# A change to a kernel

A Trainium2 kernel in raw Bass. Each change is traced through the code before it is run; then its result is given, and at the end why.

## The inputs

From the reference program:

~~~python
kernel_name = 'mk_vit_tower_d1_tok_img512_r4_ed41d7'
~~~

The reference program's inputs, by name, type and shape:

~~~text
x: float32 [64, 2, 104, 104]
L0_tok_gamma: float32 [10, 104, 104]
L0_tok_beta: float32 [10, 104, 104]
L0_tok_W: float32 [128, 10, 8, 8]
L0_tok_b: float32 [128]
L0_attn_Wqkv: float32 [1536, 128]
L0_attn_Wout: float32 [128, 512]
L0_attn_bout: float32 [128]
L0_attn_proj: float32 [64, 64]
L0_ffn_Wg: float32 [128, 8]
L0_ffn_W: float32 [8, 128, 512]
L0_ffn_V: float32 [8, 128, 512]
L0_ffn_W2: float32 [8, 512, 128]
~~~

## The kernel

This version passes the check below. Parts that the changes do not touch are left out, as marked.

~~~python
from contextlib import ExitStack
import numpy as np
import concourse.bass as bass
from concourse import mybir
F32 = mybir.dt.float32
F32R = mybir.dt.float32r
U32 = mybir.dt.uint32
I32 = mybir.dt.int32
ALU = mybir.AluOpType
ACT = mybir.ActivationFunctionType
AX_X = mybir.AxisListType.X
B, C, S = 64, 2, 104
PATCH, HALF = 8, 4
NP1 = S // PATCH
NP2 = NP1 + 1
TOK = NP1 * NP1
D = 128
HEADS, DH, NF = 8, 64, 64
F, E = 512, 8
NTOK = B * TOK
GI = 8
NG = B // GI
R0, R1 = GI * NP1, GI * NP2
NPAIR = B // 2
PT = 2 * TOK
NCH, HEAD = 3, 128
TAIL = TOK - HEAD
COLS, ROWS = divmod(HEAD, NP1)
PLACES = [run for i in range(2) for run in (
    (i, 0, i, 0, COLS, 0, NP1), (i, COLS * NP1, i, COLS, 1, 0, ROWS),
    (2, 64 * i, i, COLS, 1, ROWS, NP1 - ROWS), (2, 64 * i + NP1 - ROWS, i, COLS + 1, NP1 - COLS - 1, 0, NP1))]
QW = 2 * HEAD + 64 + TAIL + 1
NTRASH = 4 * 128
SUMS = 32
PART = TOK // 2 + 2
FIRST = [0, TOK // 2]
NSTAT = 5 * C * S * S
TT = 256
CAP = NTOK + TT
TILES_E = -(-NTOK // TT)
NT = (2 * NTOK) // TT + E
RW = D + 2
QS = DH ** -0.5
_SEGS = dict(ident=128, sel44=R1, sel0=R1, wab=2, mhalf=4, e127=HEADS * HEADS, iota8=8, iotacap=8,
# ... lines 45 to 50 left out
NCONST = _o
NKEPT = SEG["selr"][0]
NEARLY = SEG["e127"][0]
def constants():
    c = np.zeros((128, NCONST), np.float32)
    def seg(k):
        return c[:, SEG[k][0]:SEG[k][1]]
# ... lines 58 to 86 left out
def at_least(eng, sem, value):
    if not (isinstance(value, int) and value <= 0):
        eng.wait_ge(sem, value)
def wait_alone(eng, met, *waits):
    waits = [(q, v if isinstance(v, int) else eng.to_reg(v)) for q, v in waits]
    eng.wait_ge(*met)
    for q, v in waits:
        at_least(eng, q, v)
def build(nc, x, gamma, beta, convw, convb, wqkv, wout, bout, proj, wg, ffw, ffv, ffw2, const, out):
    with ExitStack() as ctx:
        cst = ctx.enter_context(nc.sbuf_tensor("cst", [128, NKEPT], F32))
        counts = ctx.enter_context(nc.sbuf_tensor("counts", [128, E], F32))
        table = ctx.enter_context(nc.sbuf_tensor("table", [1, NT, 3], I32))
        wv_all = ctx.enter_context(nc.sbuf_tensor("wv_all", [128, E, 2, F], F32))
        sorted_rows = nc.dram_tensor("sorted_rows", [E * CAP + TT + NTRASH, RW], F32, kind="Internal").ap()
        bank = [ctx.enter_context(nc.psum_tensor(f"bank{i}", [128, 512], F32)) for i in range(8)]
        tokens(nc, x, gamma, beta, convw, convb, wqkv, wout, bout, proj, wg, ffw, ffv, ffw2, const, out, cst, counts, table,
               wv_all, sorted_rows, bank)
def tokens(nc, x, gamma, beta, convw, convb, wqkv, wout, bout, proj, wg, ffw, ffv, ffw2, const, out, cst, counts, table,
               wv_all, sorted_rows, bank):
    with ExitStack() as ctx:
        def sb(name, shape, dt=F32):
            return ctx.enter_context(nc.sbuf_tensor(name, shape, dt))
        def sem(name):
            return ctx.enter_context(nc.semaphore(name))
        def K(k):
            return cst[:, SEG[k][0]:SEG[k][1]]
# ... lines 114 to 133 left out
        taken = [0]
        def piece(width, rows=128):
            taken[0] += width
            return attn[0:rows, taken[0] - width:taken[0]]
        qf = piece(8 * PT).rearrange("p (s j t) -> p s j t", s=2, j=4)
        kf = piece(NCH * HEADS * NF).rearrange("p (c n) -> p c n", c=NCH)
        gT = piece(2 * HEADS * NF).rearrange("p (i n) -> p i n", i=2)
        mm = piece(16 * (D + SUMS)).rearrange("p (s i j n) -> p s i j n", s=2, i=2, j=4)
        h2 = piece(2 * NCH * D).rearrange("p (s c n) -> p s c n", s=2, c=NCH)
        braw = attn[0:5 * NP1, 0:C * PATCH * S].rearrange("p (c k x) -> p c k x", c=C, k=PATCH)
        dsum = sb("dsum", [128, PART])
# ... lines 145 to 160 left out
        esum = sb("esum", [128, NCH])
        esum_silu = sb("esum_silu", [128, NCH])
        pick = sb("pick", [128, 2, NCH, E])
        both = sb("both", [128, NCH, E], F32R)
        before = sb("before", [128, NCH + 1, E], F32R)
        whole_numbers = sb("whole_numbers", [128, 2, 128], F32R)
        slots = sb("slots", [128, NCH, E])
        pslot = sb("pslot", [128, 2, NCH, E])
        slotf = sb("slotf", [128, 2, NCH])
        sloti = sb("sloti", [128, 2, 2, NCH], U32)
        tokid = sb("tokid", [128, NCH])
        endf = sb("endf", [1, E])
        ends = sb("ends", [1, E], I32)
        edges = sb("edges", [R1, C * PATCH, 2, HALF])
        edge_out = sb("edge_out", [R1, C * PATCH, 2, HALF])
        imgeps = sb("imgeps", [R1, 2])
        imgshift = sb("imgshift", [R1, 2])
        with ExitStack() as images:
            def sb_image(name, shape):
                return images.enter_context(nc.sbuf_tensor(name, shape, F32))
            patches = sb_image("patches", [128, 2, 5, GI, TOK])
            raw0 = sb_image("raw0", [R0, C, PATCH, S])
            raw44 = sb_image("raw44", [R1, C, PATCH, S])
            nrm0 = sb_image("nrm0", [R0, NP1, D])
            nrm44 = sb_image("nrm44", [R1, NP2, D])
            gam = sb_image("gam", [128, 5, NP1, NP1])
        taken[0] = 0
        has = piece(E * TILES_E, 1).rearrange("p (e n) -> p e n", e=E)
        tiles = piece(E, 1)
        upto = piece(E * E, 1).rearrange("p (e n) -> p e n", e=E)
        cum = piece(E, 1)
        past = piece(NT * E, 1).rearrange("p (t e) -> p t e", t=NT)
        pastn = piece(NT * E, 1).rearrange("p (t e) -> p t e", t=NT)
        owner, first_tile, inner, base, row, full, alike = [piece(NT, 1) for _ in range(7)]
        big = patches[:].rearrange("p s g b t -> p (s g b t)")
        graw = big[0:5 * NP1, 0:C * PATCH * S].rearrange("p (c k x) -> p c k x", c=C, k=PATCH)
        patched = [wv_all[0:5 * NP1].rearrange("p e m f -> p (e m f)")[:, C * PATCH * S * t:C * PATCH * S * (t + 1)]
                   .rearrange("p (x n) -> p x n", x=NP1) for t in range(2)]
        HALVES = [(0, 7), (7, NP1)]
        S_ = {}
        def s(name):
            if name not in S_:
                S_[name] = sem(name)
            return S_[name]
        o = 5 * C * PATCH * S
        wc_raw = big[:, o:o + 640].rearrange("p (g k) -> p g k", g=5)
        wo_raw = big[:, o + 640:o + 1152].rearrange("p (j e) -> p j e", j=4)
        pj_raw = big[0:NF, o + 1152:o + 1280].rearrange("p (t d) -> p t d", t=2)
        pjT = big[:, o + 1280:o + 1408]
        woT = big[:, o + 1408:o + 2432].rearrange("p (j h n) -> p j h n", j=4, h=2)
        bT = big[:, o + 2432:o + 3277].rearrange("p (g x y) -> p g x y", g=5, y=NP1)
        selr = big[:, o + 3789:o + 4301]
        wv_c = big[:, o + 3277:o + 3789].rearrange("p (j d) -> p j d", j=4)
        qkv_raw = xrow_all[:, 0:12 * D].rearrange("p (t j d) -> p t j d", t=3, j=4)
        zeros = xrow_all[:, 12 * D:12 * D + 384]
        def tails(columns):
            return columns[:, 2 * HEAD:].rearrange("p (i t) -> p i t", i=2)[:, :, 0:TAIL]
        def heads(columns):
            return columns[:, 0:2 * HEAD].rearrange("p (i t) -> p i t", i=2)
        def by_image(columns):
            return columns.rearrange("p (i t) -> p i t", i=2)
        image_sum = bank[0][0:R1, 0:4]
        h2_rows = bank[2][:, 0:NCH * (D + E)].rearrange("p (c n) -> p c n", c=NCH)
        ranks = bank[2][:, 0:(NCH + 1) * E]
        met = (s("const_in"), 16)
        expert_sync, expert_tensor, expert_scalar, expert_vector, expert_gpsimd = experts(
            nc, ctx, s, met, ffw2, out, K, ident, table, wv_all, sorted_rows, bank)
        block = ctx.enter_context(nc.Block())
        def steps(eng, step):
            def group(g, first=False, fr=True, par=0):
                for k in range(4):
                    step(4 * g + k, k, g, par, True, not (first and k < 1), not (first and k < 2),
                         not (first and k < 3), fr)
            group(0, first=True)
            for g in range(1, NG - 1):
                group(g, par=g % 2)
            group(NG - 1, fr=False, par=1)
            for k in range(3):
                step(NPAIR + k, k, NG, 0, False, k < 1, k < 2, True, False)
        def pairs(n):
            return min(n, NPAIR) if isinstance(n, int) else n
        def pairs4(n):
            return 4 * pairs(n)
        PIECES = [[(1, 0, 4)], [(0, 0, 4)], [(1, 4, 4)], [(1, 12, 2), (0, 12, 1)], [(0, 4, 4)], [(0, 8, 4)], [(1, 8, 4)]]
        NPIECE = len(PIECES)
        TURN = {1: [None, None, 0, 1], 2: [None, None, 2, 3], 3: [4, 5, 6, None]}
        NRAW, NRAW0 = GI + 2, GI
        setup_met = (s("const_in"), 16)
        def load_rows(eng, g):
            for b in range(GI):
                img = x[bass.ds(GI * g + b, 1)].rearrange("b c y x -> (b c) y x")
                eng.dma_start(raw0[NP1 * b:NP1 * (b + 1)], img.rearrange("c (y k) x -> y c k x", k=PATCH)
                              ).then_inc(s("raw0_in"), 16)
        def load_inner(eng, g, images_):
            for b in images_:
                img = x[bass.ds(GI * g + b, 1)].rearrange("b c y x -> (b c) y x")
                eng.dma_start(raw44[NP2 * b + 1:NP2 * b + NP1], img[:, HALF:S - HALF].rearrange("c (y k) x -> y c k x", k=PATCH)
                              ).then_inc(s("raw_in"), 16)
        def load_map(eng, raw, src, done):
            for q in range(5):
                eng.dma_start(raw[NP1 * q:NP1 * (q + 1)], src[C * q:C * q + C].rearrange("c (y k) x -> y c k x", k=PATCH)
                              ).then_inc(done, 16)
        def load_edges(eng, g):
            imgs = x[bass.ds(GI * g, GI)]
            for p0, k0, y0 in ((0, HALF, 0), (NP1, 0, S - HALF)):
                eng.dma_start(raw44[p0:R1:NP2, :, k0:k0 + HALF], imgs[:, :, y0:y0 + HALF]).then_inc(s("raw_in"), 16)
        pad = K("padrow").rearrange("p (a n) -> p a n", a=2)
        def pad_ends(eng, of_experts):
            for e in of_experts:
                r = eng.value_load(ends[0:1, e:e + 1], min_val=e * CAP, max_val=e * CAP + NTOK)
                eng.dma_start(sorted_rows[bass.ds(r, TT)].rearrange("(a p) n -> p a n", a=2), pad).then_inc(s("pads_out"), 16)
        @block.sync
        def _(sp):
# ... lines 274 to 291 left out
            def load_group(g):
                at_least(sp, s("norm_done"), 3 * g)
                load_rows(sp, g)
                load_inner(sp, g, range(GI))
                load_edges(sp, g)
# ... lines 297 to 326 left out
            for q in range(2):
                sp.wait_ge(s(f"h2_out{q}"), NPAIR // 2 * 16 * len(PLACES))
            sp.wait_ge(s("table_ready"), 2)
            first = [expert_sync(sp, "row_number", t) for t in range(2)]
            sp.wait_ge(s("pads_out"), 16 * (1 + E))
# ... lines 332 to 336 left out
            def image_stats(G):
                pe.wait_ge(s("part_ready"), G + 1)
                at_least(pe, s("front_evac"), NPIECE * G)
                pe.matmul(image_sum[:, 0:2], K("sel44")[0:R1], part[:, 0:2], start=True, stop=True)
                pe.matmul(image_sum[:, 2:4], K("sel0")[0:R1], part[:, 0:2], start=True, stop=True
                          ).then_inc(s("imgstat_done"), 1)
# ... lines 343 to 355 left out
            def turn_maps(o_, t, half):
                for px in range(*HALVES[half]):
                    at = 5 * NP1 * (px - HALVES[half][0])
                    q = pe.transpose(o_[:, at:at + 5 * NP1], patched[t][:, px], ident[0:5 * NP1, 0:5 * NP1])
                return q
# ... lines 361 to 367 left out
            def front(f):
                front_piece(0, f, (0, 7)[f % 2], 1)
# ... lines 370 to 391 left out
            def query_key_weights():
                pe.wait_ge(s("qkv_in"), 16)
                pe.wait_ge(s("pj_copied"), 2)
                for t in range(2):
                    for j in range(4):
                        mm_ = pe.matmul(bank[4 + t][:, 128 * j:128 * j + 128], qkv_raw[:, t, j], pjT, start=True, stop=True)
                    mm_.then_inc(s("qk_mm"), 1)
            def turn_output_weights():
                pe.wait_ge(s("wo_in"), 16)
                for j in range(4):
                    mm_ = pe.transpose(bank[6][:, 128 * j:128 * j + 128], wo_raw[:, j], ident)
                mm_.then_inc(s("wo_mm"), 1)
            def output_weights():
                pe.wait_ge(s("wo_copied"), 2)
                pe.wait_ge(s("wv_centred"), 1)
                for jj in range(2):
                    for j in range(2 * jj, 2 * jj + 2):
                        mm_ = pe.matmul(bank[6 + jj][:, 256 * (j % 2):256 * (j % 2) + 256], wv_c[:, j],
                                        woT[:, j].rearrange("p h n -> p (h n)"), start=True, stop=True)
                    mm_.then_inc(s("vo_mm"), 1)
            def gate_mean():
                pe.wait_ge(s("wg_in"), 16)
                pe.wait_ge(s("kept_in"), 16)
                pe.matmul(bank[2][:, 384:384 + E], ones, wg_sb[:], start=True, stop=True).then_inc(s("gate_mean"), 1)
# ... lines 416 to 418 left out
                def front(i):
                    if fr and k in TURN and TURN[k][i] is not None:
                        front_piece(g + 1, TURN[k][i])
                def broadcast(j):
                    pe.matmul(bank[(7, 1)[j % 2]][:, 0:PT + 2], pick_head[:, j], rparts[0:104].rearrange("p i t -> p (i t)"),
                              start=True, stop=True).then_inc(s("bc_done"), 1)
                def k_tokens(j):
                    products(bank[4 + j % 2][:, :], lambda a_: xT[:, pb, a_, 128 * j:128 * j + 128], lambda a_: wkp[:, a_]
                             ).then_inc(s("k_mm"), 1)
                def q_feature(j):
                    products(bank[4 + j % 2][:, 0:QW], lambda a_: wqp[:, a_, 128 * j:128 * j + 128],
                             lambda a_: xT[:, pb, a_, 0:QW]).then_inc(s("q_mm"), 1)
                def idle_products(count):
                    for _ in range(count):
                        pe.matmul(bank[0][:, 0:256], ident, cst[:, 0:256], start=True, stop=True)
                def rank():
                    pe.wait_ge(s("before_step"), NCH * (md + 1))
                    if a:
                        pe.wait_ge(s("ln1_x"), n + 1)
                    else:
                        pe.wait_ge(s("h2_copied"), n - 2)
                        pe.wait_ge(s("logit_read"), n - 2)
                    pe.matmul(ranks[:, :], whole_numbers[:, 0], before[:].rearrange("p c e -> p (c e)"), start=True, stop=False)
                    pe.matmul(ranks[:, 0:NCH * E], whole_numbers[:, 1], both[:].rearrange("p c e -> p (c e)"), start=False, stop=True
                              ).then_inc(s("rank_done"), 1)
# ... lines 444 to 569 left out
            def products(o_, left, right):
                pe.matmul(o_, left(0), right(0), start=True, stop=False)
                pe.matmul(o_, left(0), right(1), start=False, stop=False)
                return pe.matmul(o_, left(1), right(0), start=False, stop=True)
            def transpose_tokens(src, done):
                for ch in range(NCH):
                    t = pe.transpose(bank[3][:, 128 * ch:128 * ch + 128], src(ch), ident)
                t.then_inc(done, 1)
            def chunk(columns, ch):
                return columns[:, 128 * ch:128 * ch + 128]
            def context_head(p, i):
                pe.matmul(bank[(6, 1)[i]][:, :], xtok[:, p, i], kf[:, i], start=True, stop=False)
            def context_tails(p):
                for i in range(2):
                    r = slice(64 * i, 64 * i + TAIL)
                    t = pe.matmul(bank[(6, 1)[i]][:, :], xtok[r, p, 2], kf[r, 2], start=False, stop=True)
                    t.then_inc(s("g_done"), 1)
            def context_out(i, jj):
                o_ = bank[(6, 1)[jj]]
                for h in range(4 * jj, 4 * jj + 4):
                    col = (h // 2 % 2) * (D + HEADS)
                    t = pe.matmul(o_[64 * (h % 2):64 * (h % 2) + 64, col:col + D + HEADS], gT[:, i, NF * h:NF * h + NF],
                                  wvo[:, h], start=True, stop=True)
                t.then_inc(s("m_done"), 1)
# ... lines 594 to 598 left out
        def _(ve):
# ... lines 600 to 611 left out
            ve.wait_ge(s("raw_in"), 16 * NRAW)
            ve.tensor_reduce(colsum[:, 0:1], raw44[:].rearrange("p c k x -> p (c k x)"), AX_X, ALU.add).then_inc(s("colsum_ready"), 1)
            ve.wait_ge(s("edges_ready"), 2)
            ve.tensor_reduce(colsum[:, 1:2], edges[:].rearrange("p r e x -> p (r e x)"), AX_X, ALU.add).then_inc(s("colsum_ready"), 1)
            def image_parts(G):
                ve.wait_ge(s("colsum_ready"), 4 * (G + 1))
                sums = colsum[:].rearrange("p (s e) -> p e s", e=2)
                ve.tensor_scalar(part[:, 2:4], sums[:, 0], K("wab")[0:R1, 0:1], None, ALU.mult).then_inc(s("part_a"), 1)
                ve.wait_ge(s("part_a"), G + 1)
                at_least(ve, s("imgstat_done"), G)
                ve.scalar_tensor_tensor(out=part[:, 0:2], in0=sums[:, 1], scalar=K("wab")[0:R1, 1:2], in1=part[:, 2:4],
                                        op0=ALU.mult, op1=ALU.add).then_inc(s("part_ready"), 1)
            def image_var(G):
                ve.wait_ge(s("imgstat_done"), G + 1)
                ve.tensor_copy(imgstat[:], image_sum[:, :].rearrange("p (l s) -> p l s", l=2)).then_inc(s("imgstat_read"), 1)
                ve.wait_ge(s("imgstat_read"), G + 1)
                ve.tensor_tensor(imgtmp[:], imgstat[:, :, 0], imgstat[:, :, 0], ALU.mult).then_inc(s("mean_squared"), 1)
                ve.wait_ge(s("mean_squared"), G + 1)
                ve.tensor_tensor(imgvar[:], imgstat[:, :, 1], imgtmp[:], ALU.subtract).then_inc(s("imgvar_ready"), 1)
            def image_shift(G):
                ve.wait_ge(s("imgrstd_ready"), G + 1)
                ve.scalar_tensor_tensor(out=imgshift[:], in0=imgstat[:, :, 0], scalar=-1.0, in1=imgrstd[:],
                                        op0=ALU.mult, op1=ALU.mult).then_inc(s("imgshift_ready"), 1)
                ve.wait_ge(s("imgshift_ready"), G + 1)
                for at, lo in ((0, 0), (NP2 - 1, HALF)):
                    ve.tensor_copy(nrm44[:, at].rearrange("p (k i) -> p k i", i=PATCH)[:, :, lo:lo + HALF],
                                   imgshift[:, 0:1].unsqueeze(2).to_broadcast([R1, C * PATCH, HALF])).then_inc(s("pads_normal"), 1)
            ve.wait_ge(s("const_in"), 16)
            image_parts(0)
# ... lines 641 to 670 left out
            def norm_stats(src, which, m, stat, agg):
                for ch in range(NCH):
                    ve.bn_stats(bns[:, which, ch], src(ch)).then_inc(stat, 1)
                wait_alone(ve, setup_met, (stat, NCH * m + NCH))
                for ch in range(NCH):
                    ve.bn_aggr(mv[:, which, ch], bns[:, which, ch]).then_inc(agg, 1)
# ... lines 677 to 679 left out
            ve.wait_ge(s("convb_in"), 16)
            ve.tensor_scalar(cbeta[:], bank[2][:, 0:TOK], convb_sb[:, 0:1], None, ALU.add).then_inc(s("cbeta_ready"), 1)
            ve.wait_ge(s("cbeta_ready"), 1)
            ve.wait_ge(s("qkv_in"), 16)
# ... lines 684 to 686 left out
            def query_key_weights():
                for t, scale in ((0, QS), (1, 1.0)):
                    ve.wait_ge(s("qk_high"), t + 1)
                    hi, lo = ((wqp, wkp)[t][:, a_] for a_ in range(2))
                    ve.scalar_tensor_tensor(out=lo, in0=bank[4 + t][:, :], scalar=scale, in1=hi.bitcast(F32),
                                            op0=ALU.mult, op1=ALU.subtract).then_inc(s("qk_low"), 1)
            def late_weights():
                ve.tensor_copy(ident_gate[:, 0:D], ident)
                ve.wait_ge(s("kept_in"), 16)
                for which, square in enumerate((ones, tri)):
                    ve.tensor_copy(whole_numbers[:, which], square).then_inc(s("rank_squares"), 1)
                ve.tensor_copy(wvo[:, :, D:], K("e127").rearrange("p (h g) -> p h g", h=HEADS)).then_inc(s("wvo_ready"), 1)
                ve.wait_ge(s("sel_in"), 16)
                ve.tensor_copy(pick_head[:], selr[0:104].rearrange("p (j f) -> p j f", j=4)).then_inc(s("pick_copied"), 1)
                ve.wait_ge(s("gate_mean"), 1)
                ve.scalar_tensor_tensor(out=ident_gate[:, D:], in0=bank[2][:, 384:384 + E], scalar=-1.0 / D, in1=wg_sb[:],
                                        op0=ALU.mult, op1=ALU.add).then_inc(s("gate_centred"), 1)
                ve.wait_ge(s("bout_in"), 16)
            def step(n, k, g, par, a, b, c, d, fr):
# ... lines 706 to 708 left out
                def front(i):
                    if fr and k in TURN and TURN[k][i] is not None:
                        if TURN[k][i] == 0:
                            at_least(ve, s("conv_done"), 4 * g)
                        front_piece(g + 1, TURN[k][i], 1 - par)
                def normalise(j):
                    ve.wait_ge(s("bc_done"), 4 * mc + j + 1)
                    q = qf[:, pc, j].rearrange("p (i t) -> p i t", i=2)
                    ve.tensor_tensor(q, q, bank[(7, 1)[j % 2]][:, 0:PT + 2].rearrange("p (i t) -> p i t", i=2)[:, :, 0:TOK],
                                     ALU.mult).then_inc(s("qn_done"), 1)
                def scaled_gaps():
                    ve.wait_ge(s("ln2_rstd"), md + 1)
                    ve.tensor_tensor(gaps[:], gap[:], rstd[:, 1], ALU.mult).then_inc(s("gap_ready"), 1)
                def normal_rows():
                    at_least(ve, s(f"scattered{pd}"), 96 * half(-3))
                    for ch in range(NCH):
                        t = ve.tensor_scalar(xrow[:, pd, 0, ch, 0:D], h2[:, pd, ch], mv[:, 1, ch, 0:1],
                                             rstd[:, 1, ch:ch + 1], ALU.subtract, ALU.mult)
                    t.then_inc(s("ln2_x"), 1)
                if n > NPAIR:
                    choose(md)
                if c:
                    ve.wait_ge(s("d8_done"), mc + 1)
                    ve.tensor_scalar(dsum[:], bank[7][:, 0:PART], 1e-6, None, ALU.add).then_inc(s("dsum_ready"), 1)
                    ve.wait_ge(s("dsum_ready"), mc + 1)
                    ve.reciprocal(rden[:], dsum[:]).then_inc(s("rden_whole"), 1)
                    ve.wait_ge(s("rden_whole"), mc + 1)
                    def high(u, i):
                        at = 64 * u + 32 * i
                        return rparts[at:at + 32, i, FIRST[u]:(FIRST[1], TOK + 1)[u]]
                    def whole(u, i):
                        at = 64 * u + 32 * i
                        return rden[at:at + 32, 0:(FIRST[1], PART)[u]]
# ... lines 742 to 792 left out
                if a:
                    ve.wait_ge(s("xt_done"), n + 1)
                    ve.memset(xtok[:, pc, :, D - 1:D], 1.0).then_inc(s("x_ones"), 1)
                    ve.wait_ge(s("xT_high"), n + 1)
                    ve.tensor_tensor(xT[:, pc, 1], bank[3][:, 0:NCH * 128], xT[:, pc, 0].bitcast(F32), ALU.subtract
                                     ).then_inc(s("xT_low"), 1)
                if n == 0:
# ... lines 800 to 803 left out
                if c:
                    ve.wait_ge(s("out_done"), mc + 1)
                    for part, tok in ((heads, slice(0, HEAD)), (tails, slice(HEAD, TOK))):
                        t = ve.scalar_tensor_tensor(out=part(h1T[:, (k + 2) % 4]), in0=by_image(bank[7][:, 0:PT])[:, :, tok],
                                                    scalar=bout_sb[:, 0:1], in1=part(h1T[:, (k + 2) % 4]), op0=ALU.add, op1=ALU.add)
                    t.then_inc(s("attn_added"), 1)
                if fr and k == 0 and n > 0:
# ... lines 811 to 821 left out
            def best(m):
                ve.tensor_copy(logit[:], h2_rows[:, :, D:]).then_inc(s("logit_read"), 1)
                wait_alone(ve, setup_met, (s("logit_read"), m + 1))
                for ch in range(NCH):
                    ve.max(top[:, ch], logit[:, ch]).then_inc(s("top_ready"), 1)
                ve.wait_ge(s("top_ready"), NCH * m + NCH)
                ve.tensor_tensor(gap[:], top[:, :, 1], top[:, :, 0], ALU.subtract).then_inc(s("gap_whole"), 1)
                ve.wait_ge(s("gap_whole"), m + 1)
            def choose(m):
# ... lines 831 to 833 left out
                ve.wait_ge(s("topi_ready"), m + 1)
                ve.tensor_tensor(topf[:], topi[:, :, 0:2], K("dup").rearrange("p (c j) -> p c j", c=NCH), ALU.add
                                 ).then_inc(s("topf_ready"), 1)
                ve.wait_ge(s("topf_ready"), m + 1)
                for j in range(2):
                    t = ve.tensor_tensor(pick[:, j], K("iota8").unsqueeze(1).to_broadcast([128, NCH, E]),
                                         topf[:, :, j:j + 1].to_broadcast([128, NCH, E]), ALU.is_equal)
                t.then_inc(s("pick_ready"), 1)
                ve.wait_ge(s("pick_ready"), m + 1)
                ve.tensor_tensor(both[:], pick[:, 0], pick[:, 1], ALU.add).then_inc(s("both_ready"), 1)
                ve.wait_ge(s("both_ready"), m + 1)
                for ch in range(NCH):
                    ve.tensor_tensor(before[:, ch + 1], before[:, ch].bitcast(F32), both[:, ch].bitcast(F32), ALU.add
                                     ).then_inc(s("before_step"), 1)
                    if ch < NCH - 1:
                        ve.wait_ge(s("before_step"), NCH * m + ch + 1)
                ve.wait_ge(s("before_step"), NCH * m + NCH)
            def place(m, p, scattered):
                ve.wait_ge(s("egap_ready"), m + 1)
                at_least(ve, s(f"scattered{p}"), scattered)
                ve.tensor_scalar(esum[:], egap[:], 1.0, None, ALU.add).then_inc(s("esum_ready"), 1)
                ve.wait_ge(s("esum_ready"), m + 1)
                ve.reciprocal(xrow[:, p, 0, :, D], esum[:]).then_inc(s("w0_ready"), 1)
                ve.wait_ge(s("w0_ready"), m + 1)
                ve.tensor_tensor(xrow[:, p, 1, :, D], egap[:], xrow[:, p, 0, :, D], ALU.mult).then_inc(s("w1_ready"), 1)
                ve.wait_ge(s("rank_done"), m + 1)
                rank = ranks[:, :].rearrange("p (c e) -> p c e", c=NCH + 1)
                ve.tensor_tensor(slots[:], rank[:, 0:NCH], K("iotacap").unsqueeze(1).to_broadcast([128, NCH, E]), ALU.add
                                 ).then_inc(s("slots_ready"), 1)
                ve.tensor_copy(counts[:], rank[:, NCH]).then_inc(s("counts_ready"), 1)
                ve.tensor_copy(before[:, 0], before[:, NCH].bitcast(F32)).then_inc(s("rank_read"), 1)
                ve.wait_ge(s("slots_ready"), m + 1)
                ve.tensor_tensor(pslot[:], slots[:].unsqueeze(1).to_broadcast([128, 2, NCH, E]), pick[:], ALU.mult).then_inc(s("pslot_ready"), 1)
                ve.wait_ge(s("pslot_ready"), m + 1)
                ve.tensor_reduce(slotf[:], pslot[:], AX_X, ALU.add).then_inc(s("slotf_ready"), 1)
                ve.wait_ge(s("slotf_ready"), m + 1)
                ve.tensor_tensor(sloti[:, p], slotf[:], K("junk").rearrange("p (q j c) -> p q j c", q=2, j=2)[:, p], ALU.add
                                 ).then_inc(s("sloti_ready"), 1)
            steps(ve, step)
            link = [0]
            def chain(q):
                link[0] += 1
                q.then_inc(s("table_step"), 1)
                ve.wait_ge(s("table_step"), link[0])
            ve.wait_ge(s("counts_ready"), NPAIR)
            chain(ve.tensor_tensor(endf[:], counts[0:1], K("iotacap")[0:1], ALU.add))
            ve.tensor_copy(ends[:], endf[:]).then_inc(s("ends_ready"), 1)
            chain(ve.tensor_tensor(has[:], counts[0:1].unsqueeze(2).to_broadcast([1, E, TILES_E]),
                                   K("steps")[0:1].unsqueeze(1).to_broadcast([1, E, TILES_E]), ALU.is_gt))
            chain(ve.tensor_reduce(tiles[:], has[:], AX_X, ALU.add))
            chain(ve.tensor_tensor(upto[:], tiles[:].unsqueeze(1).to_broadcast([1, E, E]),
                                   K("incl")[0:1].rearrange("p (a b) -> p a b", a=E), ALU.mult))
            chain(ve.tensor_reduce(cum[:], upto[:], AX_X, ALU.add))
            chain(ve.tensor_tensor(past[:], K("tile")[0:1].unsqueeze(2).to_broadcast([1, NT, E]),
                                   cum[:].unsqueeze(1).to_broadcast([1, NT, E]), ALU.is_ge))
            chain(ve.tensor_tensor(pastn[:], past[:], tiles[:].unsqueeze(1).to_broadcast([1, NT, E]), ALU.mult))
            chain(ve.tensor_reduce(owner[:], past[:], AX_X, ALU.add))
            chain(ve.tensor_reduce(first_tile[:], pastn[:], AX_X, ALU.add))
            chain(ve.tensor_tensor(inner[:], K("tile")[0:1], first_tile[:], ALU.subtract))
            chain(ve.tensor_scalar(base[:], owner[:], float(CAP), None, ALU.mult))
            chain(ve.scalar_tensor_tensor(out=row[:], in0=inner[:], scalar=float(TT), in1=base[:], op0=ALU.mult, op1=ALU.add))
            ve.tensor_scalar(table[:, :, 0], row[:], float(E * CAP), None, ALU.min).then_inc(s("table_ready"), 1)
            ve.tensor_scalar(table[:, :, 1], owner[:], float(E - 1), None, ALU.min).then_inc(s("table_ready"), 1)
            chain(ve.tensor_scalar(full[:], owner[:], float(E), 32.0, ALU.is_lt, ALU.mult))
            chain(ve.tensor_tensor(alike[:, 1:], owner[:, 1:], owner[:, 0:NT - 1], ALU.is_equal))
            chain(ve.tensor_tensor(inner[:, 1:], alike[:, 1:], full[:, 1:], ALU.mult))
            ve.tensor_copy(table[:, 0:1, 2], K("lag")[0:1, 0:1])
            ve.tensor_tensor(table[:, 1:, 2], K("lag")[0:1, 1:], inner[:, 1:], ALU.subtract).then_inc(s("table_ready"), 1)
            expert_vector(ve)
        @block.scalar
        def _(ac):
            def copy_edges(G):
                ac.wait_ge(s("raw_in"), 16 * NRAW * (G + 1))
                rows = raw44[:].rearrange("p c k x -> p (c k) x")
                for e_, lo in ((0, 0), (1, S - HALF)):
                    ac.activation(edges[:, :, e_], rows[:, :, lo:lo + HALF], ACT.Copy).then_inc(s("edges_ready"), 1)
            def image_sums(G):
                at_least(ac, s("front_t"), NPIECE * G)
                at_least(ac, s("norm_done"), 3 * G)
                at_least(ac, s("part_ready"), G)
                copy_edges(G)
                ac.activation(nrm44[:, 0:NP1].rearrange("p x n -> p (x n)"), raw44[:].rearrange("p c k x -> p (c k x)"), ACT.Copy,
                              accum_out=colsum[:, 0:1]).then_inc(s("colsum_ready"), 1)
                ac.wait_ge(s("edges_ready"), 2 * (G + 1))
                ac.activation(edge_out[:], edges[:], ACT.Copy, accum_out=colsum[:, 1:2]).then_inc(s("colsum_ready"), 1)
            def image_squares(G, summed=2):
                ac.wait_ge(s("edges_ready"), 2 * (G + 1))
                if summed:
                    ac.wait_ge(s("colsum_ready"), 4 * G + summed)
                ac.activation(nrm44[:, 0:NP1].rearrange("p x n -> p (x n)"), raw44[:].rearrange("p c k x -> p (c k x)"), ACT.Square,
                              accum_out=colsum[:, 2:3]).then_inc(s("colsum_ready"), 1)
                ac.activation(edge_out[:], edges[:], ACT.Square, accum_out=colsum[:, 3:4]).then_inc(s("colsum_ready"), 1)
            def image_norm(G, kind):
                l, rows = ((1, R0), (0, R1))[kind]
                ac.wait_ge(s("imgshift_ready"), G + 1)
                if kind == 0:
                    ac.wait_ge(s("raw0_in"), 16 * NRAW0 * (G + 1))
                at_least(ac, s("front_t"), NPIECE * G)
                def scaled(to, src):
                    ac.activation(to, src, ACT.Identity, bias=imgshift[0:rows, l:l + 1], scale=imgrstd[0:rows, l:l + 1]
                                  ).then_inc(s("norm_done"), 1)
# ... lines 935 to 960 left out
            def query_key_weights():
                for t in range(2):
                    ac.wait_ge(s("qk_mm"), t + 1)
                    ac.mul((wqp, wkp)[t][:, 0], bank[4 + t][:, :], (QS, 1.0)[t]).then_inc(s("qk_high"), 1)
            def turned_output_weights():
                ac.wait_ge(s("setup_zero"), 3)
                ac.wait_ge(s("wo_mm"), 1)
                for h in range(2):
                    ac.copy(woT[64 * h:64 * h + 64, :, h], bank[6][64 * h:64 * h + 64, :].rearrange("p (j n) -> p j n", j=4)
                            ).then_inc(s("wo_copied"), 1)
            def output_weights():
                for jj in range(2):
                    ac.wait_ge(s("vo_mm"), jj + 1)
                    ac.copy(wvo[:, 4 * jj:4 * jj + 4, 0:D], bank[6 + jj][:, :].rearrange("p (h n) -> p h n", h=4)
                            ).then_inc(s("vo_copied"), 1)
# ... lines 976 to 978 left out
                def m_copy(f):
                    i, jj = f // 2, f % 2
                    ac.wait_ge(s("m_done"), 4 * mb + f + 1)
                    ac.copy(mm[:, pb, i, 2 * jj:2 * jj + 2, 0:D + HEADS],
                            bank[(6, 1)[jj]][:, 0:2 * (D + HEADS)].rearrange("p (j n) -> p j n", j=2)).then_inc(s("m_evac"), 1)
                def q_exponent(j):
                    ac.wait_ge(s("q_mm"), 4 * mb + j + 1)
                    ac.activation(by_image(qf[:, pb, j])[:, :, 0:HEAD], by_image(bank[4 + j % 2][:, 0:2 * HEAD]), ACT.Exp)
                    ac.activation(by_image(qf[:, pb, j])[:, :, HEAD:], tails(bank[4 + j % 2][:, 0:NCH * 128]),
                                  ACT.Exp).then_inc(s("q_exp"), 1)
# ... lines 989 to 1044 left out
        def _(po):
            def root(dst, src, tmp, eps, half, v_done, r_done, turn):
                po.tensor_scalar(tmp, src, eps, 1.0, ALU.add, ALU.mult).then_inc(v_done, 1)
                po.wait_ge(v_done, turn + 1)
                po.tensor_tensor(dst, tmp, half, ALU.pow).then_inc(r_done, 1)
            def image_root(G):
                wait_alone(po, setup_met, (s("imgvar_ready"), G + 1), (s("norm_done"), 3 * G))
                root(imgrstd[:], imgvar[:], imgeps[:], 1e-7, K("mhalf")[0:R1, 0:2], s("imgeps_ready"), s("imgrstd_ready"), G)
            po.memset(raw44[:, 1], 0.0).then_inc(s("pads_zero"), 1)
            po.wait_ge(s("const_in"), 16)
            image_root(0)
            po.wait_ge(s("tok_in"), 16)
            po.wait_ge(s("kept_in"), 16)
            def step(n, k, g, par, a, b, c, d, fr):
                mb, mc, md = n - 1, n - 2, n - 3
                pb, pc, pd = (k + 1) % 2, k % 2, (k + 1) % 2
                if a:
                    wait_alone(po, setup_met, (s("ln1_mv"), NCH * (n + 1)), (s("ln1_x"), n))
                    root(rstd[:, 0], mv[:, 0, :, 1], vare[:, 0], 1e-5, K("mhalf")[:, 0:NCH], s("ln1_vare"), s("ln1_rstd"), n)
                def scatter(chunks, p=pd):
                    for ch in chunks:
                        for j in range(2):
                            po.indirect_dma_start(sorted_rows, bass.IndirectOffsetOnAxis(sloti[:, p, j, ch:ch + 1], 0),
                                                  xrow[:, p, j, ch], None).then_inc(s(f"scattered{p}"), 16)
                if a and n > 3:
                    wait_alone(po, setup_met, (s("sloti_ready"), md), (s("w1_ready"), md))
                    scatter(range(NCH), 1 - pd)
                late = n + 1 < NPAIR
                before_root = {NPAIR: 3, NPAIR + 1: 2}.get(n, 1)
                if d:
                    wait_alone(po, setup_met, (s("ln2_x"), md + 1), (s("tok_next"), md))
                    po.tensor_copy(xrow[:, pd, 1, :, 0:D], xrow[:, pd, 0, :, 0:D]).then_inc(s("row_ready"), 1)
                    for j in range(2):
                        po.tensor_copy(xrow[:, pd, j, :, D + 1], tokid[:]).then_inc(s("row_ready"), 1)
                    wait_alone(po, setup_met, (s("row_ready"), 3 * (md + 1)))
                    po.tensor_scalar(tokid[:], tokid[:], float(PT), 1.0, ALU.add, ALU.mult).then_inc(s("tok_next"), 1)
                if d and not late:
                    wait_alone(po, setup_met, (s("sloti_ready"), md + 1), (s("w1_ready"), md + 1))
                    scatter(range(before_root))
                if c:
                    wait_alone(po, setup_met, (s("ln2_mv"), NCH * (mc + 1)), (s("ln2_x"), mc))
                    root(rstd[:, 1], mv[:, 1, :, 1], vare[:, 1], 1e-5, K("mhalf")[:, 0:NCH], s("ln2_vare"), s("ln2_rstd"), mc)
                if d and not late:
                    wait_alone(po, setup_met, (s("sloti_ready"), md + 1))
                    scatter(range(before_root, NCH))
                if fr and k == 0:
                    image_root(g + 1)
            steps(po, step)
            expert_gpsimd(po)
def experts(nc, ctx, s, met, ffw2, out, K, ident, table, wv_all, sorted_rows, bank):
    def sb(name, shape, dt=F32):
        return ctx.enter_context(nc.sbuf_tensor(name, shape, dt))
# ... lines 1097 to 1105 left out
    def steps(step):
        def run(eng):
            step(0, 0, 0, 0, True, False, True)
            step(1, 0, 1, 1, True, True, True)
            with eng.Fori(0, (NT - 4) // 4) as i:
                for u in range(4):
                    step(4 * i + 2 + u, 2 * i + 1 + u // 2, u % 2, (2 + u) % 4, True, True, True)
            step(NT - 2, NT // 2 - 1, 0, (NT - 2) % 4, True, True, False)
            step(NT - 1, NT // 2 - 1, 1, (NT - 1) % 4, False, True, False)
        return run
    def expert_of(eng, t):
        return eng.value_load(table[0:1, bass.ds(t, 1), 1], min_val=0, max_val=E - 1)
    def sync(sp, what, e):
# ... lines 1119 to 1121 left out
        def row_number(t):
            return sp.value_load(table[0:1, bass.ds(t, 1), 0], min_val=0, max_val=E * CAP)
        if what == "row_number":
            return row_number(e)
        def rows(t, h, p, r=None):
            if r is None:
                r = row_number(t)
            at_least(sp, s("tok_t"), t - 1)
            at_least(sp, s("meta_done"), t - 1)
            sp.dma_start(xr[:, p], sorted_rows[bass.ds(r, TT)].rearrange("(p a) n -> p a n", a=2)
                         ).then_inc(s(f"rows_in{p}"), 16)
# ... lines 1133 to 1137 left out
    def tensor(pe):
        def turn(t, h, p):
            pe.wait_ge(s(f"rows_in{p}"), 16 * (h + 1))
            at_least(pe, s("xT_low_e"), t - 1)
            for a in range(2):
                q = pe.transpose(bank[6 + p][:, 128 * a:128 * a + 128], xr[:, p, a, 0:D], ident)
            q.then_inc(s("tok_t"), 1)
# ... lines 1145 to 1157 left out
        def down(t, p, e):
            pe.wait_ge(s("h_done"), 4 * t + 4)
            if isinstance(t, int) and t == 0:
                pe.wait_ge(s("w2_in"), 16 * E)
            at_least(pe, s("y_scaled"), t - 1)
            for a in range(2):
                for fc in range(4):
                    q = pe.matmul(bank[4 + p][:, D * a:D * a + D], hid[:, p, fc, 128 * a:128 * a + 128],
                                  w2[:, bass.ds(e, 1), fc].rearrange("p e n -> p (e n)"), start=(fc == 0), stop=(fc == 3))
            q.then_inc(s("y_done"), 1)
        def step(t, h, p, w, more, prev, more2):
            hidden(t, p, w, 0)
            hidden(t, p, w, 1)
            if more:
                turn(t + 1, h + p, 1 - p)
            if prev:
                down(t - 1, 1 - p, expert_of(pe, t - 1))
            hidden(t, p, w, 2)
            hidden(t, p, w, 3)
        pe.wait_ge(s("table_ready"), 2)
        turn(0, 0, 0)
        steps(step)(pe)
        down(NT - 1, 1, expert_of(pe, NT - 1))
    def scalar(ac):
        def high_w(t, w):
            e = expert_of(ac, t)
            at_least(ac, s("hv_done"), 4 * (t - 3))
            ac.copy(wv[:, w, 0].rearrange("p m n -> p (m n)"),
                    wv_all[:, bass.ds(e, 1)].rearrange("p e m n -> p (e m n)")).then_inc(s("w_high"), 1)
        def copy_x(t, h, p):
            ac.wait_ge(s("tok_t"), t + 1)
            at_least(ac, s("hv_done"), 4 * (t - 1))
            ac.copy(xT[:, p, 0], bank[6 + p][:, 0:TT]).then_inc(s("xT_high_e"), 1)
        def step(t, h, p, w, more, prev, more2):
            for fc in range(4):
                if more and fc == 2:
                    copy_x(t + 1, h + p, 1 - p)
                    if more2:
                        high_w(t + 2, (w + 2) % 4)
                ac.wait_ge(s("hv_done"), 4 * t + fc + 1)
                at_least(ac, s("h_done"), 4 * t + fc - 1)
                ac.activation(sil[:, fc % 2], bank[fc][:, 0:TT], ACT.Silu).then_inc(s("silu_done"), 1)
        ac.wait_ge(s("table_ready"), 2)
        ac.wait_ge(s("weights_in"), 16 * 2 * E)
        ac.wait_ge(s("conv_done"), NPAIR)
# ... lines 1203 to 1206 left out
    def vector(ve):
        def low_w(t, w):
            e = expert_of(ve, t)
            ve.wait_ge(s("w_high"), t + 1)
            at_least(ve, s("hv_done"), 4 * (t - 3))
            ve.tensor_tensor(wv[:, w, 1].rearrange("p m n -> p (m n)"),
                             wv_all[:, bass.ds(e, 1)].rearrange("p e m n -> p (e m n)"),
                             wv[:, w, 0].rearrange("p m n -> p (m n)").bitcast(F32), ALU.subtract).then_inc(s("w_low"), 1)
        def meta(t, h, p):
            ve.wait_ge(s(f"rows_in{p}"), 16 * (h + 1))
            at_least(ve, s("y_scaled"), t - 1)
            ve.tensor_copy(meta_[:, p], xr[:, p, :, D:]).then_inc(s("meta_done"), 1)
        def low_x(t, p):
            ve.wait_ge(s("xT_high_e"), t + 1)
            ve.tensor_tensor(xT[:, p, 1], bank[6 + p][:, 0:TT], xT[:, p, 0].bitcast(F32), ALU.subtract
                             ).then_inc(s("xT_low_e"), 1)
        def product(t, p, fc):
            ve.wait_ge(s("silu_done"), 4 * t + fc + 1)
            if fc == 0:
                at_least(ve, s("y_done"), t - 1)
            ve.tensor_tensor(hid[:, p, fc], sil[:, fc % 2], bank[fc][:, TT:2 * TT], ALU.mult).then_inc(s("h_done"), 1)
        def scale(t, h, p):
            ve.wait_ge(s("y_done"), t + 1)
            ve.wait_ge(s("meta_done"), t + 1)
            ve.wait_ge(s(f"added{p}"), 32 * h + 16)
            ve.tensor_copy(dest[:, p], meta_[:, p, :, 1])
            for a in range(2):
                q = ve.tensor_scalar(yo[:, p, a], bank[4 + p][:, D * a:D * a + D], meta_[:, p, a, 0:1], None, ALU.mult)
            q.then_inc(s("y_scaled"), 1)
        def step(t, h, p, w, more, prev, more2):
            if more:
                low_w(t + 1, (w + 1) % 4)
            product(t, p, 0)
            product(t, p, 1)
            if more:
                low_x(t + 1, 1 - p)
            if prev:
                scale(t - 1, h - 1 + p, 1 - p)
            if more:
                meta(t + 1, h + p, 1 - p)
            product(t, p, 2)
            product(t, p, 3)
        ve.wait_ge(s("table_ready"), 3)
        ve.wait_ge(s("weights_in"), 16 * 2 * E)
        low_w(0, 0)
        meta(0, 0, 0)
        low_x(0, 0)
        steps(step)(ve)
        scale(NT - 1, NT // 2 - 1, 1)
    def gpsimd(po):
        def add(t, h, p):
            if not (isinstance(t, int) and t == 0):
                others = po.value_load(table[0:1, bass.ds(t, 1), 2], min_val=16, max_val=16 + 32 * NT)
                wait_alone(po, met, (s("y_scaled"), t + 1), (s(f"added{p}"), 32 * h + 16), (s(f"added{1 - p}"), others))
            else:
                wait_alone(po, met, (s("y_scaled"), t + 1), (s(f"added{p}"), 32 * h + 16))
            for a in range(2):
                po.indirect_dma_start(out, bass.IndirectOffsetOnAxis(dest[:, p, a:a + 1], 0), yo[:, p, a], None,
                                      compute_op=ALU.add).then_inc(s(f"added{p}"), 16)
        pad = K("padrow").rearrange("p (a n) -> p a n", a=2)
        for p in range(2):
            po.dma_start(out[NTOK + 128 * p:NTOK + 128 * p + 128], pad[:, p, 0:D]).then_inc(s(f"added{p}"), 16)
        po.wait_ge(s("table_ready"), 3)
        add(0, 0, 0)
        add(1, 0, 1)
        with po.Fori(1, NT // 2) as i:
            add(2 * i, i, 0)
            add(2 * i + 1, i, 1)
        for p in range(2):
            po.wait_ge(s(f"added{p}"), 16 * NT + 16)
    return sync, tensor, scalar, vector, gpsimd
_INS = ["x", "L0_tok_gamma", "L0_tok_beta", "L0_tok_W", "L0_tok_b", "L0_attn_Wqkv", "L0_attn_Wout", "L0_attn_bout",
        "L0_attn_proj", "L0_ffn_Wg", "L0_ffn_W", "L0_ffn_V", "L0_ffn_W2"]
def kernel(**inputs):
    import numpy as _np
    import concourse.bacc as _bacc
    from concourse import mybir as _mybir
    from concourse.bass_utils import run_bass_kernel_spmd as _run
    nc = _bacc.Bacc("TRN2", target_bir_lowering=False, num_devices=1)
    arrays, args = {}, []
    for name in _INS:
        a = _np.ascontiguousarray(inputs[name])
        arrays[f"in_{name}"] = a
        args.append(nc.dram_tensor(f"in_{name}", a.shape, _mybir.dt.from_np(a.dtype), kind="ExternalInput").ap())
    c = constants()
    arrays["in_const"] = c
    args.append(nc.dram_tensor("in_const", c.shape, F32, kind="ExternalInput").ap())
    args.append(nc.dram_tensor("out_rows", (NTOK + TT, D), F32, kind="ExternalOutput").ap())
    build(nc, *args)
# ... lines 1296 to 1298 left out
~~~

## The check

Each version is built for the chip and then run in the instruction-level simulator with its race detector on. The run must end, and the outputs must be finite and agree with the reference within bounds. A version can fail by a data race, a semaphore race, a deadlock, NaN or inf, wrong values, a read of memory that it has not written, or a refusal by the build. The simulator fills memory that was never written with NaN and refuses most reads of bytes that still belong to an earlier tile.

## Change 1, to the kernel above

~~~diff
--- before.py
+++ after.py
@@ -191,7 +191,9 @@
         cum = piece(E, 1)
         past = piece(NT * E, 1).rearrange("p (t e) -> p t e", t=NT)
         pastn = piece(NT * E, 1).rearrange("p (t e) -> p t e", t=NT)
-        owner, first_tile, inner, base, row, full, alike = [piece(NT, 1) for _ in range(7)]
+        owner, first_tile, whole, inner, nobody, base, row, alike = [piece(NT, 1) for _ in range(8)]
+        sums = piece(E, 1)
+        spare = piece(1, 1)
         big = patches[:].rearrange("p s g b t -> p (s g b t)")
         graw = big[0:5 * NP1, 0:C * PATCH * S].rearrange("p (c k x) -> p c k x", c=C, k=PATCH)
         patched = [wv_all[0:5 * NP1].rearrange("p e m f -> p (e m f)")[:, C * PATCH * S * t:C * PATCH * S * (t + 1)]
@@ -883,22 +885,23 @@
             chain(ve.tensor_reduce(tiles[:], has[:], AX_X, ALU.add))
             chain(ve.tensor_tensor(upto[:], tiles[:].unsqueeze(1).to_broadcast([1, E, E]),
                                    K("incl")[0:1].rearrange("p (a b) -> p a b", a=E), ALU.mult))
-            chain(ve.tensor_reduce(cum[:], upto[:], AX_X, ALU.add))
+            chain(ve.tensor_reduce(sums[:], upto[:], AX_X, ALU.add))
+            chain(ve.tensor_scalar(spare[:], sums[:, E - 1:E], -1.0, float(NT), ALU.mult, ALU.add))
+            chain(ve.tensor_tensor(cum[:], sums[:], spare[:].to_broadcast([1, E]), ALU.add))
             chain(ve.tensor_tensor(past[:], K("tile")[0:1].unsqueeze(2).to_broadcast([1, NT, E]),
                                    cum[:].unsqueeze(1).to_broadcast([1, NT, E]), ALU.is_ge))
             chain(ve.tensor_tensor(pastn[:], past[:], tiles[:].unsqueeze(1).to_broadcast([1, NT, E]), ALU.mult))
             chain(ve.tensor_reduce(owner[:], past[:], AX_X, ALU.add))
             chain(ve.tensor_reduce(first_tile[:], pastn[:], AX_X, ALU.add))
-            chain(ve.tensor_tensor(inner[:], K("tile")[0:1], first_tile[:], ALU.subtract))
-            chain(ve.tensor_scalar(base[:], owner[:], float(CAP), None, ALU.mult))
+            chain(ve.tensor_tensor(whole[:], K("tile")[0:1], first_tile[:], ALU.subtract))
+            chain(ve.tensor_tensor(inner[:], whole[:], spare[:].to_broadcast([1, NT]), ALU.subtract))
+            chain(ve.tensor_scalar(nobody[:], inner[:], 0.0, float(2 * E * CAP), ALU.is_lt, ALU.mult))
+            chain(ve.scalar_tensor_tensor(out=base[:], in0=owner[:], scalar=float(CAP), in1=nobody[:], op0=ALU.mult, op1=ALU.add))
             chain(ve.scalar_tensor_tensor(out=row[:], in0=inner[:], scalar=float(TT), in1=base[:], op0=ALU.mult, op1=ALU.add))
             ve.tensor_scalar(table[:, :, 0], row[:], float(E * CAP), None, ALU.min).then_inc(s("table_ready"), 1)
             ve.tensor_scalar(table[:, :, 1], owner[:], float(E - 1), None, ALU.min).then_inc(s("table_ready"), 1)
-            chain(ve.tensor_scalar(full[:], owner[:], float(E), 32.0, ALU.is_lt, ALU.mult))
-            chain(ve.tensor_tensor(alike[:, 1:], owner[:, 1:], owner[:, 0:NT - 1], ALU.is_equal))
-            chain(ve.tensor_tensor(inner[:, 1:], alike[:, 1:], full[:, 1:], ALU.mult))
-            ve.tensor_copy(table[:, 0:1, 2], K("lag")[0:1, 0:1])
-            ve.tensor_tensor(table[:, 1:, 2], K("lag")[0:1, 1:], inner[:, 1:], ALU.subtract).then_inc(s("table_ready"), 1)
+            chain(ve.tensor_scalar(alike[:], inner[:], 1.0, 32.0, ALU.is_ge, ALU.mult))
+            ve.tensor_tensor(table[:, :, 2], K("lag")[0:1], alike[:], ALU.subtract).then_inc(s("table_ready"), 1)
             expert_vector(ve)
         @block.scalar
         def _(ac):
~~~

### Trace

**Step 1. Hunks in order.**
- Hunk 1 replaces the seven `[1, NT]` pieces of `attn` by eight. `full` goes, `whole` and `nobody` come, and `sums` (E wide) and `spare` (1 wide) are added.
- Hunk 2a: the reduce writes `sums`; `spare = NT - sums[E-1]`; `cum = sums + spare`.
- Hunk 2b: `whole = tile - first_tile`, `inner = whole - spare`, `nobody = (inner < 0) * 2*E*CAP`, `base = owner*CAP + nobody`.
- Hunk 2c: `alike = (inner >= 1) * 32`, and `table[:, :, 2] = lag - alike` in one write. The old `full`, `alike`, `inner` chain and the `tensor_copy` of entry 0 go.
- Semaphores touched are `table_step` and `table_ready`.

**Step 2. Sizes.** NTOK = 64·169 = 10816, CAP = 11072, TILES_E = 43 and NT = 84 + 8 = 92. The pieces sum to 344 + 8 + 64 + 8 + 736 + 736 + 8·92 + 8 + 1 = 2641 columns. The first user of the same `attn`, `qf`, alone takes 8·PT = 2704. There is room. The new names do not collide: `whole(u, i)` is local to the Vector `step`, and the `sums` of `image_parts` is local too.

**Step 3. Who writes each new operand first?** `sums` is written by a chained reduce, then `spare` reads `sums[:, E-1:E]`. `cum` reads both, `inner` reads `whole` and `spare`, and `nobody` and then `base` follow. Each producer is inside `chain`, which increments `table_step` and waits for `link[0]`. The Trainium skill warns that the drain of VectorE does not make a same-engine read-after-write safe, and here the semaphore does. All operands are in SBUF on partition 0, so no quadrants differ.

**Step 4. Can `spare` be negative?** The 21632 assignments give at most (21632 + 8·255)/256 = 92.46 tiles, so the sum is at most 92 and `spare` is at least 0. The mean padding is half a tile per expert, near 88.5 tiles in total, so `spare` is normally about 3 or 4. It is zero only if nearly every expert's count falls just past a multiple of 256.

**Step 5. Table by hand with `spare` = 4.**
- t = 0: every `cum` is at least 4, so `owner` = 0, `first_tile` = 0, `inner` = -4 and `nobody` = 177152. `row` = 177152 - 1024 = 176128, cut by the min to E·CAP = 88576, the spare tile. Expert 0 is named, which is legal.
- t = 4: `inner` = 0 and `nobody` = 0, so `row` is the owner's base. An empty expert 0 has `cum[0]` = 4 and is past, so `owner` = 1, again with inner 0.
- A middle tile gives `inner` = t - 4 - first_tile, the right index within the expert.
- t = 91: `cum[7]` = 92, so `owner` is at most 7.

The rows are bounded, exact in fp32, and every real tile is visited. The change moves the empty tiles from the end of the order to its front.

**Step 6. Column 2 and `table_ready`.** `inner >= 1` means that the previous tile belongs to the same expert, which is the old condition for a real tile. Empty tiles have negative `inner`, so they keep the full `lag`, as `full` = 0 gave them before. Entry 0 is `lag[0]` because `inner[0]` is never above 0. `table_ready` still receives three increments in Vector order, and its waits are for 2 and 3. The constant `lag` is in left-out lines, but its use is unaltered.

**Step 7. Is the spare tile's data there for t = 0?** The sync engine waits `sp.wait_ge(s("pads_out"), 16 * (1 + E))` after taking the first two row numbers. That total covers eight `pad_ends` writes and one more, which fits the pad of rows E·CAP to E·CAP + 255. The issuing line is left out. The earlier version also read this tile, at its last indices, so the contents themselves are not new.

**Step 8. What does tile 0 now add to, and what orders it?** The Pool engine first issues, for p in 0, 1:
`po.dma_start(out[NTOK + 128 * p:NTOK + 128 * p + 128], pad[:, p, 0:D]).then_inc(s(f"added{p}"), 16)`.
So `added0` covers out rows 10816 to 10943, and `added1` covers 10944 to 11071. Then `add(0, 0, 0)` takes the static branch:
`wait_alone(po, met, (s("y_scaled"), t + 1), (s(f"added{p}"), 32 * h + 16))`, that is `y_scaled` ≥ 1 and `added0` ≥ 16. Nothing there concerns `added1`.

Formerly tile 0 was the first tile of the first expert with tokens. With a full 256 real tokens it touched none of the rows from NTOK up. Now it is an empty tile, whose destinations are the token ids of pad rows. The filler of `padrow` is in left-out lines. However, `out` has exactly TT = 256 extra rows, and the two `indirect_dma_start` of one `add` have no wait between them. The layout therefore points to 256 distinct pad ids, half of them in 10944 to 11071.

**Step 9. Does another path order the `added1` pad write before tile 0's accumulate?**
- `y_scaled` ≥ 1 comes from `scale(0, 0, 0)`, called in step(1) with h - 1 + p = 0. It waits `y_done` ≥ 1, `meta_done` ≥ 1 and `added0` ≥ 16.
- `added1` ≥ 16 is first awaited in `scale(1, ...)` and `add(1, 0, 1)`, both later.
- `table_ready` ≥ 3 comes from Vector and says nothing about these DMAs.
- Both DMAs are issued from Pool, but the Trainium skill's DMA page says that a shared queue does not order two DMAs' writes; only the full completion semaphore does. It also warns that a plain write landing inside an accumulate's read and write is lost.

No line closes this. The plain write of rows 10944 to 11071 and tile 0's accumulate into them are unordered whenever `spare` ≥ 1.

**Step 10. The remaining adds.** Tile 1 waits `added1` ≥ 16 itself. If empty, its unreduced `lag[1]` should also demand tile 0's adds. Later tiles wait their own parity. The values in question are pad rows scaled by a pad weight and land beyond NTOK, so real results should not move.

**Step 11. Weighing.** The table arithmetic, the chained reads and the counts hold. The fault is the front placement of empty tiles, against a first `add` that waits for only one of the two pad writes of `out`. Uncertainty remains in the unseen pad ids and in how the detector treats indirect destinations. The forecast is a data race in DRAM on rows of `out` above NTOK.

Verdict before the run: it fails with a data race (chance of passing: 27 in 100).

### Result

The version failed with a data race.

~~~text
RaceCondition: Single-core race (core 0)
READ(out_rows) without proper synchronization with prior op WRITE(out_rows) that updates added1 to 16, but this READ only waited on added1 >= 0. Both are SDMA packets (numbered per (queue, engine) ring, over the whole run, in the order their producers registered them): prior is packets on SWDGE queue 0 (qPoolDynamic) engines 0,1,2,3,4,5,6,7,8,9,10,11,12,13,14,15 (#193 on engine 0); current is packet #194 on SWDGE queue 0 (qPoolDynamic) engine 8: one is a single packet on engine 8 and the other is sprayed over several engines, of which that one is not known to move, alone, the bytes both touch, [cut]
Prior Instruction I-13412 :  PL DMACopy out=[dt.float32@out_rows_set+1400832:[[128, 128], [1, 128]]] in=[dt.float32@cst_set+845:[[1266, 128], [1, 128]]] queue=qPoolDynamic mode=Copy oob_is_err=True cce_op=AluOpType.bypass single_packet=False ant_dge_precooked=False  update:S[added1]+=16
Current Instruction I-13419 :  PL DMACopy out=[dt.float32@out_rows_set:[[128, 11072], [1, 128]]] in=[dt.float32@yo_set:[[512, 128], [1, 128]], dt.uint32@dest_set:[[4, 128], [1, 1]], R[Pool_last_index_13417]] queue=qPoolDynamic mode=Copy oob_is_err=True cce_op=AluOpType.add single_packet=False ant_dge_precooked=False  update:S[added0]+=16
~~~

## Trying a fix

Steps 8 and 9 found this fault. The prior write starts at element 1400832 = 10944·128 of `out` and updates `added1`; the accumulate updating `added0` waited on `added1 >= 0`. The static branch of `add` must supply that missing wait; the message is cut after the ring explanation.

~~~diff
--- before.py
+++ after.py
@@ -1263,5 +1263,5 @@
                 wait_alone(po, met, (s("y_scaled"), t + 1), (s(f"added{p}"), 32 * h + 16), (s(f"added{1 - p}"), others))
             else:
-                wait_alone(po, met, (s("y_scaled"), t + 1), (s(f"added{p}"), 32 * h + 16))
+                wait_alone(po, met, (s("y_scaled"), t + 1), (s(f"added{p}"), 32 * h + 16), (s(f"added{1 - p}"), 16))
             for a in range(2):
                 po.indirect_dma_start(out, bass.IndirectOffsetOnAxis(dest[:, p, a:a + 1], 0), yo[:, p, a], None,
~~~

Tile 0 now waits for both full pad writes before it accumulates, so the front placement of empty tiles stays. The pad write that raises `added1` to 16 is issued by Pool before this wait, and the next increments of `added1` come from `add(1, 0, 1)`, issued by Pool after it, so neither a deadlock nor an uncounted early increment follows. Tile 1 should wait for tile 0 through `lag[1]`, whose definition is left out. That unseen constant and a second fault hidden behind the first are the remaining risks, and they weigh little. Chance of passing: 88 in 100.

The patched version passed the check.

The run confirms that a wait for `added1` at 16 before tile 0's accumulates removes the race, and that no second fault appears; the patched version was not run on a chip. The patch cures the fault and keeps the empty tiles in front. It gives up only the overlap of tile 0's adds with the second pad write. A wait in `gpsimd` between the pad loop and `add(0, 0, 0)` would order the same pair. The reading of `lag[1]` was a guess at a left-out line.

## Why change 1 failed

The deciding rule is in the Trainium skill's DMA page: one queue does not order a later DMA's read or write after an earlier DMA's write, a wait for the full completion semaphore does, and a plain write that lands inside an accumulate's read and write is lost.

In the kernel before change 1 the same wait stood, protected only by data: tile 0 normally held 256 real tokens, whose rows lie below NTOK. The hazard is real on a chip (not run), but the unordered pad write covers only rows 10944 to 11071 of `out`, above NTOK; the lines that would show how those rows are used are left out.

The trace in hindsight. Steps 8 and 9 decided it, and both hold. Recounted: NT 92, the pieces 2641 against 2704, the clamp 88576, `row` 176128 before the min, and the call of `scale(0, 0, 0)` from step(1) all hold.

Step 8's pad ids rested on the left-out filler of `padrow`, a guess; the conflict supports ids from 10944 on in tile 0, since the kernel before the change passed with the same wait. Step 10's claim that real results should not move rests on those ids too; the patched version's pass agrees with it. The doubt about indirect destinations is settled so far that the checker does report such an accumulate. The trace named no second fault, and the patched version showed none.

To carry over. When a change reorders work items, check the first item's special-case wait against the rows it now touches: a missing wait on another DMA's completion semaphore may have been covered only by the old item's data.
